# Edge phase rescheduled across the tensor, scalar and vector engines: new stage orders and shorter lags, a split source comparison, split weight casts, and a deeper sums ring

A Trainium2 kernel in raw Bass, reviewed for correctness before it was run.

## The reference

~~~python
import numpy as np
import jax
import jax.numpy as jnp
def _softmax(x, axis=-1):
    return jax.nn.softmax(x, axis=axis)
def _gelu(x):
    return jax.nn.gelu(x, approximate=True)
def _silu(x):
    return jax.nn.silu(x)
def _sigmoid(x):
    return jax.nn.sigmoid(x)
def _layernorm(x, axis=-1, eps=1e-05):
    m = jnp.mean(x, axis=axis, keepdims=True)
    v = jnp.var(x, axis=axis, keepdims=True)
    return (x - m) / jnp.sqrt(v + eps)
def _scatter_add(tgt, idx, src, axis=0):
    return tgt.at[idx].add(src)
def _segment_sum(src, seg, n):
    return jax.ops.segment_sum(src, seg, n)
kernel_name = 'mk_gnn_resnorm_d1_gnn_r32_f2cac2'
def setup_inputs(seed: int=0):
    np.random.seed(seed)
    _w = jnp.asarray
    def _rec_inputs():
        import jax
        import jax.numpy as jnp
        _gk = jax.random.key(seed)
        x = -0.000202 + 1 * jax.random.normal(jax.random.fold_in(_gk, 1), (50000, 256), jnp.float32)
        src = jax.random.randint(jax.random.fold_in(_gk, 2), (50000,), 0, 50000, jnp.int32)
        dst = jnp.minimum((50000 * jax.random.uniform(jax.random.fold_in(_gk, 3), (50000,)) ** 2.0).astype(jnp.int32), 49999)
        _o = jnp.argsort(dst, stable=True)
        src = src[_o]
        dst = dst[_o]
        edge_attr_64 = -5.3897e-05 + 0.999841 * jax.random.normal(jax.random.fold_in(_gk, 12), (50000, 64), jnp.float32)
        edge_weight1 = jax.random.uniform(jax.random.fold_in(_gk, 13), (50000, 1), jnp.float32, 0.0, 0.999998)
        return (x, src, dst, edge_attr_64, edge_weight1)
    x, src, dst, edge_attr_64, edge_weight1 = _rec_inputs()
    def _L0_gnn_setup():
        import jax, jax.numpy as jnp
        import numpy as np
        LOG2 = float(np.log(2.0))
        def ssp(x):
            return jax.nn.softplus(x) - LOG2
        N_ATOMS, N_EDGES, N_HF, N_RBF = (25000, 12500, 256, 64)
        key = jax.random.key(seed)
        ks = jax.random.split(key, 16)
        s = 1.0 / np.sqrt(N_HF)
        sr = 1.0 / np.sqrt(N_RBF)
        return {'x': jax.random.normal(ks[0], (N_ATOMS, N_HF), jnp.float32), 'rbf': jax.random.normal(ks[1], (N_EDGES, N_RBF), jnp.float32), 'dist_cut': jax.random.uniform(ks[2], (N_EDGES, 1), jnp.float32), 'idx_i': jax.random.randint(ks[3], (N_EDGES,), 0, N_ATOMS), 'idx_j': jax.random.randint(ks[4], (N_EDGES,), 0, N_ATOMS), 'W_in2f': jax.random.normal(ks[5], (N_HF, N_HF), jnp.float32) * s, 'Wf1': jax.random.normal(ks[6], (N_RBF, N_HF), jnp.float32) * sr, 'bf1': jnp.zeros((N_HF,), jnp.float32), 'Wf2': jax.random.normal(ks[7], (N_HF, N_HF), jnp.float32) * s, 'bf2': jnp.zeros((N_HF,), jnp.float32), 'Wo1': jax.random.normal(ks[8], (N_HF, N_HF), jnp.float32) * s, 'bo1': jnp.zeros((N_HF,), jnp.float32), 'Wo2': jax.random.normal(ks[9], (N_HF, N_HF), jnp.float32) * s, 'bo2': jnp.zeros((N_HF,), jnp.float32)}
    _L0_gnn_all = _L0_gnn_setup()
    _L0_gnn_in = {k: v for k, v in _L0_gnn_all.items() if k in ('W_in2f', 'Wf1', 'bf1', 'Wf2', 'bf2', 'Wo1', 'bo1', 'Wo2', 'bo2')}
    del _L0_gnn_all
    return {'x': x, 'src': src, 'dst': dst, 'edge_attr_64': edge_attr_64, 'edge_weight1': edge_weight1, 'L0_gnn_W_in2f': _L0_gnn_in['W_in2f'], 'L0_gnn_Wf1': _L0_gnn_in['Wf1'], 'L0_gnn_bf1': _L0_gnn_in['bf1'], 'L0_gnn_Wf2': _L0_gnn_in['Wf2'], 'L0_gnn_bf2': _L0_gnn_in['bf2'], 'L0_gnn_Wo1': _L0_gnn_in['Wo1'], 'L0_gnn_bo1': _L0_gnn_in['bo1'], 'L0_gnn_Wo2': _L0_gnn_in['Wo2'], 'L0_gnn_bo2': _L0_gnn_in['bo2']}
def reference(x, src, dst, edge_attr_64, edge_weight1, L0_gnn_W_in2f, L0_gnn_Wf1, L0_gnn_bf1, L0_gnn_Wf2, L0_gnn_bf2, L0_gnn_Wo1, L0_gnn_bo1, L0_gnn_Wo2, L0_gnn_bo2):
    import jax
    import jax.numpy as jnp
    def _L0_gnn_ref(x, rbf, dist_cut, idx_i, idx_j, W_in2f, Wf1, bf1, Wf2, bf2, Wo1, bo1, Wo2, bo2):
        import jax, jax.numpy as jnp
        import numpy as np
        LOG2 = float(np.log(2.0))
        def ssp(x):
            return jax.nn.softplus(x) - LOG2
        N_ATOMS, N_EDGES, N_HF, N_RBF = (25000, 12500, 256, 64)
        n_atoms = x.shape[0]
        h = x @ W_in2f
        Wij = ssp(rbf @ Wf1 + bf1) @ Wf2 + bf2
        Wij = Wij * dist_cut
        x_ij = h[idx_j] * Wij
        m = jax.ops.segment_sum(x_ij, idx_i, num_segments=n_atoms)
        m = ssp(m @ Wo1 + bo1) @ Wo2 + bo2
        return x + m
    x = _layernorm(x + _L0_gnn_ref(x, edge_attr_64, edge_weight1, src, dst, L0_gnn_W_in2f, L0_gnn_Wf1, L0_gnn_bf1, L0_gnn_Wf2, L0_gnn_bf2, L0_gnn_Wo1, L0_gnn_bo1, L0_gnn_Wo2, L0_gnn_bo2), axis=-1)
    return x
_drawn_inputs = setup_inputs
def setup_inputs(seed=0):
    import zlib
    import numpy as np
    out = dict(_drawn_inputs(seed))
    spreads = {'L0_gnn_bf1': (0.0, 0.8),
     'L0_gnn_bf2': (0.0, 0.509),
     'L0_gnn_bo1': (0.0, 0.336),
     'L0_gnn_bo2': (0.0, 0.1)}
    factors = {}
    for name, (base, spread) in spreads.items():
        noise = np.random.default_rng([zlib.crc32(name.encode()), seed]).standard_normal(out[name].shape)
        drawn = base * np.exp(spread * noise) if base else spread * noise
        out[name] = jnp.asarray(drawn.astype(out[name].dtype))
    for name, factor in factors.items():
        out[name] = (out[name] * factor).astype(out[name].dtype)
    return out
~~~

## The kernel before

This version passed the check below.

~~~python
from contextlib import ExitStack
import concourse.bass as bass
from concourse import mybir
ALU = mybir.AluOpType
ACT = mybir.ActivationFunctionType
F32 = mybir.dt.float32
F32R = mybir.dt.float32r
I32 = mybir.dt.int32
P = 128
R = 4
RING = 12
XRING = 10
ARING = 2
SRING = 2
AHEAD = 22
FIRST_CLEARS = 24
CLEARS_A_STEP = 15
LOG2 = 0.6931471805599453
LN_MAX = 40.0
EPS = 1e-5
class Group:
    def __init__(self, number, parity, nth, rows):
        self.n, self.par, self.nth, self.rows = number, parity, nth, rows
        self.p = rows // R
        self.slot = number % RING
        self.xs = number % XRING
        self.xnth = number // XRING + 1
        self.last = number - RING
def wait(eng, sem, value):
    if isinstance(value, int) and value <= 0:
        return
    eng.wait_ge(sem, value)
def build(nc, t, out):
    N, D = t["x"].shape
    E = N
    G, A = t["edge_attr_64"].shape[:2]
    H = D // P
    ROWS = R * P
    assert D == 2 * P and 2 * A == P and G == -(-E // ROWS) and E % R == 0
    TAIL = E - (G - 1) * ROWS
    def group(n):
        return Group(n, n % 2, n // 2 + 1, ROWS if n < G - 1 else TAIL)
    def run(*stages, before={}):
        for s in range(G + max(lag for _, lag in stages)):
            if s in before:
                before[s]()
            for stage, lag in stages:
                if 0 <= s - lag < G:
                    stage(group(s - lag))
    acc = nc.dram_tensor("acc", [N + R * P, D], F32, kind="Internal").ap()
    with ExitStack() as ctx:
        def sb(name, shape, dt=F32):
            return ctx.enter_context(nc.sbuf_tensor(name, shape, dt))
        def sem(name):
            return ctx.enter_context(nc.semaphore(name))
        pair = [ctx.enter_context(nc.psum_tensor(f"pair{i}", [P, 2, 512], F32)) for i in range(4)]
        bank = [pair[i // 2][:, i % 2] for i in range(8)]
        ident = sb("ident", [P, P])
        later = sb("later", [P, R, P])
        ones_r = sb("ones_r", [P, P], F32R)
        sums = sb("sums", [P, RING, R, D])
        w_in, wf2, wo1 = (sums[:, k // 2, k % 2 * H:(k % 2 + 1) * H] for k in range(3))
        w_in_h, w_in_l, wf2_h, wf2_l, wo1_h, wo1_l = (
            sb(n, [P, H, D], F32R) for n in ("w_in_h", "w_in_l", "wf2_h", "wf2_l", "wo1_h", "wo1_l"))
        wo2_h, wo2_l = w_in_h, w_in_l
        bo1, bo2, wf1, bo2_l = (sums[:, RING - 1, k] for k in range(4))
        bo2_h, ones = sums[:, RING - 2, 0].bitcast(F32R), sums[:, RING - 2, 1, 0:P]
        bo2_l = bo2_l.bitcast(F32R)
        wf1_h = sb("wf1_h", [P, D], F32R)
        wf1_hl = sb("wf1_hl", [P, D], F32R)
        bf1, bf2 = (sb(n, [P, H]) for n in ("bf1", "bf2"))
        neg_bf1 = sb("neg_bf1", [P, H])
        bf1_two = sb("bf1_two", [P, H, 2])
        bias_w = sb("bias_w", [P, H])
        bo2_hl = sb("bo2_hl", [P, D], F32R)
        src_i = sums[:, 2, 0:2].rearrange("p k d -> p (k d)")[:, 0:R * G].bitcast(I32).rearrange("p (r g) -> p r g", r=R)
        src_t, wgt_t = (sb(n, [P, R, G]) for n in ("src_t", "wgt_t"))
        dst_t = sb("dst_t", [P, R, G], I32)
        spare_i = sb("spare_i", [P, 1], I32)
        spare_f = sb("spare_f", [P, R])
        to_spare = sb("to_spare", [P, R, G])
        half = sb("half", [P, 1])
        neg_half = sb("neg_half", [P, R])
        CLEAR = 2
        fill = sb("fill", [P, CLEAR, D])
        attr = sb("attr", [P, ARING, ROWS])
        srcb = sb("srcb", [P, SRING, ROWS], I32)
        xg = sb("xg", [P, XRING, R, D])
        src_ix = [sb(f"src_ix{k}", [P, R], I32) for k in range(RING)]
        x_h, x_l = (sb(n, [P, 2, H, R, P], F32R) for n in ("x_h", "x_l"))
        a_h, a_l = (sb(n, [P, R, P], F32R) for n in ("a_h", "a_l"))
        zs, ssp = (sb(n, [P, H, 512]) for n in ("zs", "ssp"))
        ssp_h, ssp_l = (sb(n, [P, 2, H, R, P], F32R) for n in ("ssp_h", "ssp_l"))
        FROM = [0, 4, 7, 9]
        same = sb("same", [P, 2, R * (R + 1) // 2, P], F32R)
        alike = sb("alike", [P, 2, R])
        move = sb("move", [P, R])
        h_sb, msg = (sb(n, [P, H, 512]) for n in ("h_sb", "msg"))
        msg_h, msg_l = (sb(n, [P, H, R, P], F32R) for n in ("msg_h", "msg_l"))
        m_h, m_l = (sb(n, [P, R, D], F32R) for n in ("m_h", "m_l"))
        MRING, DEPTH, NRING = 4, 3, 4
        m_in = sums[:, 0:MRING]
        res = sums[:, MRING:MRING + DEPTH]
        normed = sums[:, MRING + DEPTH:MRING + DEPTH + NRING]
        x_in = xg
        grown = [zs, h_sb]
        ssp2, ssp2_h, ssp2_l = [ssp, msg], ssp_h, ssp_l
        wo2 = attr[:, G % ARING].rearrange("p (h d) -> p h d", h=H)
        squares = srcb[:].rearrange("p u c -> p (u c)").bitcast(F32).rearrange("p (r d) -> p r d", d=D)
        total, neg_mean, square, veps, rstd = (sb(n, [P, DEPTH, R]) for n in ("total", "neg_mean", "square", "veps", "rstd"))
        dve_own = sem("dve_own")
        dst_in, src_in, wgt_in, tab_made = sem("dst_in"), sem("src_in"), sem("wgt_in"), sem("tab_made")
        bo1_in, fill_made, cleared = sem("bo1_in"), sem("fill_made"), sem("cleared")
        made = sem("made")
        bo2_zero, bo2_in = sem("bo2_zero"), sem("bo2_in")
        wf1_in, w_in_in, b_in, wf2_in, wo1_in, wo2_in = (sem(n) for n in ("wf1_in", "w_in_in", "b_in", "wf2_in", "wo1_in", "wo2_in"))
        w_in_cast, wf2_cast, wo1_cast, wo2_cast = (sem(n) for n in ("w_in_cast", "wf2_cast", "wo1_cast", "wo2_cast"))
        wf1_made, w_in_made, wf2_made, wo1_made, wo2_made = (sem(n) for n in ("wf1_made", "w_in_made", "wf2_made", "wo1_made", "wo2_made"))
        two_made, bias_ps, bias_made = sem("two_made"), sem("bias_ps"), sem("bias_made")
        attr_in = [sem(f"attr_in{u}") for u in range(ARING)]
        srcb_in = [sem(f"srcb_in{u}") for u in range(SRING)]
        xg_in = [sem(f"xg_in{u}") for u in range(XRING)]
        added = sem("added")
        src_ready = sem("src_ready")
        same_ready = sem("same_ready")
        move_ready = sem("move_ready")
        xt_ps = sem("xt_ps")
        xh_sb, xl_sb = sem("xh_sb"), sem("xl_sb")
        ah_sb, al_sb = sem("ah_sb"), sem("al_sb")
        z_ps = sem("z_ps")
        abs_sb, exp_sb, ln_sb, ssp_sb, ssph_sb, sspl_sb = (
            sem(n) for n in ("abs_sb", "exp_sb", "ln_sb", "ssp_sb", "ssph_sb", "sspl_sb"))
        h_ps, w_ps = sem("h_ps"), sem("w_ps")
        h_kept = sem("h_kept")
        msg_sb = sem("msg_sb")
        msgh_sb, msgl_sb = sem("msgh_sb"), sem("msgl_sb")
        m_ps = sem("m_ps")
        mh_sb, ml_sb = sem("mh_sb"), sem("ml_sb")
        y_ps, y_sb = sem("y_ps"), sem("y_sb")
        pool_step = sem("pool_step")
        m_got = [sem(f"m_got{u}") for u in range(MRING)]
        x_got = [sem(f"x_got{u}") for u in range(XRING)]
        mt_ps = sem("mt_ps")
        exp2, ln2, ssp2_sb, ssp2h_sb, ssp2l_sb = (sem(n) for n in ("exp2", "ln2", "ssp2_sb", "ssp2h_sb", "ssp2l_sb"))
        o_ps = sem("o_ps")
        res_sb, mean_sb = sem("res_sb"), sem("mean_sb")
        square_sb, square_dve = sem("square_sb"), sem("square_dve")
        veps_sb = sem("veps_sb")
        rstd_sb, norm_sb = sem("rstd_sb"), sem("norm_sb")
        stored = [sem(f"stored{u}") for u in range(NRING)]
        block = ctx.enter_context(nc.Block())
        CLEARS = N // P // CLEAR
        TABLES = 1 + R
        assert N // P % CLEAR == 0
        CLEAR_REST = len(range(CLEARS * CLEAR * P, N + R * P, CLEAR * P))
        def rows_of(ap, g):
            return ap[bass.ds(g.n * ROWS, g.rows)]
        def xg_count(g):
            return sum(16 * R for n in range(g.xs, g.n + 1, XRING))
        def col(table, r, g):
            return table[0:g.p, r, bass.ds(g.n, 1)]
        @block.sync
        def _(sp):
            def load_attr(n):
                g, u = group(n), n % ARING
                wait(sp, al_sb, n - ARING + 1)
                for k in range(2):
                    sp.dma_start(attr[k * A:(k + 1) * A, u], t["edge_attr_64"][n]).then_inc(attr_in[u], 16)
            def load_src(n):
                g, u = group(n), n % SRING
                wait(sp, same_ready, (n - SRING + 1) * R)
                sp.dma_start(srcb[:, u], t["src_rows"][n].partition_broadcast(P)).then_inc(srcb_in[u], 16)
            sp.dma_start(dst_t[:].rearrange("p r g -> p (r g)"), t["dst"].rearrange("p r g -> p (r g)")).then_inc(dst_in, 16)
            load_attr(0)
            sp.dma_start(bo1, t["L0_gnn_bo1"].partition_broadcast(P)).then_inc(bo1_in, 16)
            sp.dma_start(src_i.rearrange("p r g -> p (r g)"), t["src"].rearrange("p r g -> p (r g)")).then_inc(src_in, 16)
            sp.dma_start(wgt_t[:].rearrange("p r g -> p (r g)"), t["edge_weight1"].rearrange("p r g -> p (r g)")).then_inc(wgt_in, 16)
            load_attr(1)
            load_src(0)
            sp.wait_ge(fill_made, 1)
            clears = 0
            def clear_to(count):
                nonlocal clears
                for c in range(clears, min(count, CLEARS)):
                    sp.dma_start(acc[c * CLEAR * P:(c + 1) * CLEAR * P, :].rearrange("(p k) d -> p (k d)", k=CLEAR), fill[:, 0:CLEAR].rearrange("p k d -> p (k d)")).then_inc(cleared, 16)
                clears = max(clears, min(count, CLEARS))
            clear_to(FIRST_CLEARS)
            for a in range(CLEARS * CLEAR * P, N + R * P, CLEAR * P):
                b = min(a + CLEAR * P, N + R * P)
                sp.dma_start(acc[a:b, :].rearrange("(p k) d -> p (k d)", k=CLEAR), fill[0:(b - a) // CLEAR].rearrange("p k d -> p (k d)")).then_inc(cleared, 16)
            for n in range(2, G + 1):
                if n < G:
                    load_attr(n)
                load_src(n - 1)
                clear_to(FIRST_CLEARS + (n - 1) * CLEARS_A_STEP)
            assert clears == CLEARS
            wait(sp, al_sb, G - ARING + 1)
            sp.dma_start(wo2, t["L0_gnn_Wo2"]).then_inc(wo2_in, 16)
            def fetch_m(g):
                if g.n == 0:
                    sp.wait_ge(added, 16 * R * G)
                wait(sp, mt_ps, (g.n - MRING + 1) * H)
                sp.dma_start(m_in[0:g.p, g.n % MRING].rearrange("p r d -> p (r d)"), rows_of(acc, g).rearrange("(p r) d -> p (r d)", r=R)).then_inc(m_got[g.n % MRING], 16)
            def fetch_x(g):
                if g.n < XRING:
                    sp.wait_ge(xt_ps, 2 * max(n + 1 for n in range(G) if n % XRING == g.xs))
                wait(sp, res_sb, g.n - XRING + 1)
                sp.dma_start(x_in[0:g.p, g.xs].rearrange("p r d -> p (r d)"), rows_of(t["x"], g).rearrange("(p r) d -> p (r d)", r=R)).then_inc(x_got[g.xs], 16)
            def store(g):
                u = g.n % NRING
                sp.wait_ge(norm_sb, g.n + 1)
                sp.dma_start(rows_of(out, g).rearrange("(p r) d -> p (r d)", r=R), normed[0:g.p, u].rearrange("p r d -> p (r d)")).then_inc(stored[u], 16)
            for n in range(G - XRING, G):
                fetch_x(group(n % XRING))
            for s in range(G + 8):
                if s < G:
                    fetch_m(group(s))
                if 8 <= s:
                    store(group(s - 8))
                if XRING <= s - 1 < G:
                    fetch_x(group(s - 1))
            for u in range(NRING):
                sp.wait_ge(stored[u], 16 * len(range(u, G, NRING)))
        @block.gpsimd
        def _(pool):
            pool.memset(ident[:], 0.0).then_inc(pool_step, 1)
            pool.memset(later[:], 1.0).then_inc(pool_step, 1)
            pool.memset(neg_half[:], -0.5).then_inc(made, 1)
            pool.memset(half[:], 0.5).then_inc(made, 1)
            pool.memset(ones, 1.0).then_inc(made, 1)
            pool.memset(bo2, 0.0).then_inc(bo2_zero, 1)
            pool.iota(spare_i[:], [[0, 1]], base=N, channel_multiplier=1).then_inc(made, 1)
            pool.wait_ge(pool_step, 2)
            pool.affine_select(out=ident[:], in_=ident[:], compare_op=ALU.not_equal, fill=1.0, base=0,
                               pattern=[[-1, P]], channel_multiplier=1).then_inc(made, 1)
            pool.affine_select(out=later[:, 0], in_=later[:, 0], compare_op=ALU.is_ge, fill=0.0, base=0,
                               pattern=[[1, P]], channel_multiplier=-1).then_inc(made, 1)
            def gather(r):
                def stage(g):
                    if g.n == 0 and r == 0:
                        pool.wait_ge(dst_in, 16)
                    if r == 0:
                        wait(pool, xt_ps, (g.n - XRING + 1) * 2)
                    pool.indirect_dma_start(xg[0:g.p, g.xs, r], None, t["x"],
                                            bass.IndirectOffsetOnAxis(ap=dst_t[0:g.p, r, g.n:g.n + 1], axis=0)).then_inc(xg_in[g.xs], 16)
                return stage
            def scatter(r):
                def stage(g):
                    if r == 0:
                        if g.n == 0:
                            pool.wait_ge(cleared, 16 * (CLEARS + CLEAR_REST))
                        pool.wait_ge(src_ready, g.n + 1)
                        wait(pool, added, g.n * R * 16)
                    if r % 2 == 0:
                        pool.wait_ge(y_sb, g.n * 2 + r // 2 + 1)
                    pool.indirect_dma_start(acc, bass.IndirectOffsetOnAxis(ap=src_ix[g.slot][0:g.p, r:r + 1], axis=0),
                                            sums[0:g.p, g.slot, r], None, compute_op=ALU.add).then_inc(added, 16)
                return stage
            gathered = 0
            def gather_to(count):
                nonlocal gathered
                while gathered < min(count, G * R):
                    gather(gathered % R)(group(gathered // R))
                    gathered += 1
            gather_to(AHEAD * R)
            for n in range(G):
                for r in range(R):
                    scatter(r)(group(n))
                gather_to(AHEAD * R + (n + 1) * (G - AHEAD) * R // (G - 4))
            def norm(g):
                u = g.n % DEPTH
                pool.wait_ge(square_sb, g.n + 1)
                pool.wait_ge(square_dve, g.n + 1)
                pool.tensor_scalar(veps[0:g.p, u], square[0:g.p, u], 1.0 / D, EPS, ALU.mult, ALU.add).then_inc(veps_sb, 1)
                pool.wait_ge(veps_sb, g.n + 1)
                pool.tensor_tensor(rstd[0:g.p, u], veps[0:g.p, u], neg_half[0:g.p], ALU.pow).then_inc(rstd_sb, 1)
                pool.wait_ge(rstd_sb, g.n + 1)
                wait(pool, stored[g.n % NRING], g.n // NRING * 16)
                for r in range(R):
                    last = pool.tensor_scalar(normed[0:g.p, g.n % NRING, r], res[0:g.p, u, r], neg_mean[0:g.p, u, r:r + 1],
                                              rstd[0:g.p, u, r:r + 1], ALU.add, ALU.mult)
                last.then_inc(norm_sb, 1)
            run((norm, 0))
        @block.tensor
        def _(pe):
            pe.wait_ge(made, 6)
            def filter_bias():
                pe.wait_ge(two_made, 2)
                pe.wait_ge(wf2_in, 16)
                for m in range(H):
                    for k in range(H):
                        last = pe.matmul(bank[5][:, 2 * m:2 * m + 2], wf2[:, k, m * P:(m + 1) * P], bf1_two[:, k], start=k == 0, stop=k == H - 1)
                last.then_inc(bias_ps, 1)
            def three(o, stat_h, stat_l, mov_h, mov_l):
                terms = [ab for sh, sl, mh, ml in zip(stat_h, stat_l, mov_h, mov_l) for ab in ((sh, mh), (sh, ml), (sl, mh))]
                for n, (a, b) in enumerate(terms):
                    last = pe.matmul(o, a, b, start=n == 0, stop=n == len(terms) - 1)
                return last
            def turn_x(q):
                def stage(g):
                    pe.wait_ge(xg_in[g.xs], xg_count(g))
                    wait(pe, xl_sb, (g.n - 1) * 2 + q + 1)
                    for h in range(H):
                        for k in range(2):
                            c = (h * 2 + k) * P
                            last = pe.transpose(bank[q][:, c:c + g.p], xg[0:g.p, g.xs, 2 * q + k, h * P:(h + 1) * P], ident[0:g.p, 0:g.p])
                    last.then_inc(xt_ps, 1)
                return stage
            def filter1(g):
                if g.n == 0:
                    pe.wait_ge(wf1_made, 1)
                pe.wait_ge(al_sb, g.n + 1)
                wait(pe, ssp_sb, g.n * H)
                for h in range(H):
                    o = bank[2 + h][:].rearrange("m (r e) -> m r e", r=R)[:, :, 0:g.p]
                    pe.matmul(o, wf1_hl[:, h * P:(h + 1) * P], a_h[:, :, 0:g.p], start=True, stop=False)
                    last = pe.matmul(o, wf1_hl[:, h * P:(h + 1) * P], a_l[:, :, 0:g.p], start=False, stop=True)
                last.then_inc(z_ps, 1)
            def transposed(m, psum, w_h, w_l, in_h, in_l):
                cols = slice(m * P, (m + 1) * P)
                return three(psum, [w_h[:, k, cols] for k in range(H)], [w_l[:, k, cols] for k in range(H)], in_h, in_l)
            def h_of(m):
                def stage(g):
                    if g.n == 0:
                        pe.wait_ge(w_in_made, 1)
                    if m == 0:
                        pe.wait_ge(xl_sb, g.n * 2 + 2)
                    wait(pe, h_kept, g.n * H + m)
                    transposed(m, bank[4][:].rearrange("f (r e) -> f r e", r=R)[:, :, 0:g.p], w_in_h, w_in_l,
                               [x_h[:, g.par, k, :, 0:g.p] for k in range(H)], [x_l[:, g.par, k, :, 0:g.p] for k in range(H)]).then_inc(h_ps, 1)
                return stage
            def w_of(m):
                def stage(g):
                    if g.n == 0:
                        pe.wait_ge(wf2_made, 1)
                        pe.wait_ge(bias_made, 1)
                    if m == 0:
                        pe.wait_ge(sspl_sb, g.n * H + H)
                    wait(pe, msg_sb, g.n * H + m)
                    transposed(m, bank[5][:].rearrange("f (r e) -> f r e", r=R)[:, :, 0:g.p], wf2_h, wf2_l,
                               [ssp_h[:, g.par, k, :, 0:g.p] for k in range(H)], [ssp_l[:, g.par, k, :, 0:g.p] for k in range(H)]).then_inc(w_ps, 1)
                return stage
            def out1(q):
                def stage(g):
                    if g.n == 0:
                        pe.wait_ge(wo1_made, 1)
                    if q == 0:
                        pe.wait_ge(msgl_sb, g.n * H + H)
                    wait(pe, ml_sb, g.n * R + 2 * q)
                    for k in range(2):
                        last = three(bank[6][0:g.p, k * D:(k + 1) * D],
                                     [msg_h[:, h, 2 * q + k, 0:g.p] for h in range(H)], [msg_l[:, h, 2 * q + k, 0:g.p] for h in range(H)],
                                     [wo1_h[:, h] for h in range(H)], [wo1_l[:, h] for h in range(H)])
                    last.then_inc(m_ps, 1)
                return stage
            def summed(q):
                def stage(g):
                    pe.wait_ge(ml_sb, g.n * R + 2 * q + 2)
                    if q == 0:
                        pe.wait_ge(same_ready, g.n * R + R)
                    wait(pe, y_sb, g.n * 2 + q)
                    for k in range(2):
                        b = 2 * q + k
                        o = bank[7][0:g.p, k * D:(k + 1) * D]
                        for a in range(b + 1):
                            for m in (m_h, m_l):
                                last = pe.matmul(o, same[0:g.p, g.par, FROM[a] + b - a, 0:g.p], m[0:g.p, a],
                                                 start=a == 0 and m is m_h, stop=a == b and m is m_l)
                    last.then_inc(y_ps, 1)
                return stage
            run((w_of(1), 2), (summed(0), 3), (h_of(0), 1), (summed(1), 3), (filter1, 0), (turn_x(0), 0),
                (out1(0), 2), (turn_x(1), 0), (w_of(0), 1), (h_of(1), 1), (out1(1), 2), before={1: filter_bias})
            def turn2(h):
                def stage(g):
                    pe.wait_ge(m_got[g.n % MRING], (g.n // MRING + 1) * 16)
                    wait(pe, ssp2_sb, g.n - 1)
                    for r in range(R):
                        last = pe.transpose(pair[g.par][:, h, r * P:r * P + g.p], m_in[0:g.p, g.n % MRING, r, h * P:(h + 1) * P], ident[0:g.p, 0:g.p])
                    last.then_inc(mt_ps, 1)
                return stage
            def out2(q):
                def stage(g):
                    if g.n == 0:
                        pe.wait_ge(wo2_made, 3)
                    pe.wait_ge(ssp2l_sb, g.n + 1)
                    wait(pe, res_sb, g.n - 1)
                    for k in range(2):
                        r = 2 * q + k
                        o = pair[2 + g.par][0:g.p, q, k * D:(k + 1) * D]
                        pe.matmul(o, ones_r[:, 0:g.p], bo2_hl[:], start=True, stop=False)
                        for h in range(H):
                            for sp2, w in ((ssp2_h, wo2_h), (ssp2_h, wo2_l), (ssp2_l, wo2_h)):
                                last = pe.matmul(o, sp2[:, g.par, h, r, 0:g.p], w[:, h, :], start=False, stop=h == H - 1 and sp2 is ssp2_l)
                    last.then_inc(o_ps, 1)
                return stage
            run((turn2(0), 0), (turn2(1), 0), (out2(0), 2), (out2(1), 2))
        @block.scalar
        def _(act):
            for k in range(2):
                act.dma_start(wf1[k * A:(k + 1) * A, :], t["L0_gnn_Wf1"]).then_inc(wf1_in, 16)
            for b, name in ((bf1, "L0_gnn_bf1"), (bf2, "L0_gnn_bf2")):
                act.dma_start(b[:], t[name]).then_inc(b_in, 16)
            for w, name, got in ((w_in, "L0_gnn_W_in2f", w_in_in), (wf2, "L0_gnn_Wf2", wf2_in), (wo1, "L0_gnn_Wo1", wo1_in)):
                act.dma_start(w, t[name]).then_inc(got, 16)
            act.wait_ge(bo2_zero, 1)
            act.dma_start(bo2[0:2], t["L0_gnn_bo2"].partition_broadcast(2)).then_inc(bo2_in, 16)
            act.preload_act_table_set("natural_log_exp_and_others")
            def weights():
                for w, wh, got, count, done in ((w_in, w_in_h, w_in_in, 16, w_in_cast), (wf2, wf2_h, wf2_in, 16, wf2_cast),
                                                (wo1, wo1_h, wo1_in, 16, wo1_cast)):
                    act.wait_ge(got, count)
                    act.activation(wh[:], w, ACT.Copy).then_inc(done, 1)
            def high(out_, in_, done):
                act.activation(out_, in_, ACT.Copy).then_inc(done, 1)
            def x_high(q):
                def stage(g):
                    act.wait_ge(xt_ps, g.n * 2 + q + 1)
                    wait(act, h_ps, (g.n - 1) * H)
                    high(x_h[:, g.par, :, 2 * q:2 * q + 2, 0:g.p], bank[q][:].rearrange("f (h k e) -> f h k e", h=H, k=2)[:, :, :, 0:g.p], xh_sb)
                return stage
            def a_high(g):
                act.wait_ge(attr_in[g.n % ARING], (g.n // ARING + 1) * 32)
                wait(act, z_ps, g.n)
                high(a_h[:, :, 0:g.p], attr[:, g.n % ARING].rearrange("f (r e) -> f r e", r=R)[:, :, 0:g.p], ah_sb)
            def absolute(h):
                def stage(g):
                    if g.n == 0:
                        act.wait_ge(b_in, 16 * 2)
                    act.wait_ge(z_ps, g.n + 1)
                    wait(act, ssp_sb, (g.n - 1) * H + h + 1)
                    act.activation(zs[:, h], bank[2 + h][:], ACT.Abs, bias=bf1[:, h:h + 1]).then_inc(abs_sb, 1)
                return stage
            def expo(h):
                def stage(g):
                    act.wait_ge(abs_sb, g.n * H + h + 1)
                    act.activation(zs[:, h], zs[:, h], ACT.Exp, scale=-1.0).then_inc(exp_sb, 1)
                return stage
            def loga(h):
                def stage(g):
                    act.wait_ge(exp_sb, g.n * H + h + 1)
                    act.activation(zs[:, h], zs[:, h], ACT.Ln, bias=half[:], scale=0.5).then_inc(ln_sb, 1)
                return stage
            def ssp_high(h):
                def stage(g):
                    act.wait_ge(ssp_sb, g.n * H + h + 1)
                    wait(act, w_ps, (g.n - 1) * H)
                    high(ssp_h[:, g.par, h], ssp[:, h].rearrange("m (r e) -> m r e", r=R), ssph_sb)
                return stage
            def keep_h(m):
                def stage(g):
                    act.wait_ge(h_ps, g.n * H + m + 1)
                    wait(act, msg_sb, (g.n - 1) * H + m + 1)
                    act.activation(h_sb[:, m], bank[4][:], ACT.Copy).then_inc(h_kept, 1)
                return stage
            def msg_high(m):
                def stage(g):
                    act.wait_ge(msg_sb, g.n * H + m + 1)
                    wait(act, m_ps, g.n * 2)
                    high(msg_h[:, m], msg[:, m].rearrange("f (r e) -> f r e", r=R), msgh_sb)
                return stage
            def m_high(q):
                def stage(g):
                    if g.n == 0:
                        act.wait_ge(wgt_in, 16)
                    act.wait_ge(m_ps, g.n * 2 + q + 1)
                    wait(act, y_ps, g.n * 2)
                    for k in range(2):
                        r = 2 * q + k
                        act.activation(m_h[0:g.p, r], bank[6][0:g.p, k * D:(k + 1) * D], ACT.Copy, scale=col(wgt_t, r, g)).then_inc(mh_sb, 1)
                return stage
            def keep_y(q):
                def stage(g):
                    act.wait_ge(y_ps, g.n * 2 + q + 1)
                    wait(act, added, (g.last + 1) * R * 16)
                    act.activation(sums[0:g.p, g.slot, 2 * q:2 * q + 2].rearrange("e k d -> e (k d)"), bank[7][0:g.p], ACT.Copy).then_inc(y_sb, 1)
                return stage
            run((keep_y(0), 4), (msg_high(1), 3), (ssp_high(0), 2), (ssp_high(1), 2), (keep_h(0), 2), (absolute(0), 1),
                (absolute(1), 1), (expo(0), 1), (m_high(0), 3), (keep_y(1), 4), (expo(1), 1), (x_high(0), 1), (loga(0), 1),
                (loga(1), 1), (x_high(1), 1), (keep_h(1), 2), (m_high(1), 3), (a_high, 0), (msg_high(0), 2), before={1: weights})
            act.wait_ge(wo2_in, 16)
            act.wait_ge(h_ps, G * H)
            act.activation(wo2_h[:], wo2, ACT.Copy).then_inc(wo2_cast, 1)
            def expo2(g):
                act.wait_ge(mt_ps, g.n * H + H)
                wait(act, ssp2_sb, g.n - 1)
                act.activation(grown[g.par][:].rearrange("m h n -> m (h n)"), pair[g.par][:].rearrange("m h n -> m (h n)"), ACT.Exp).then_inc(exp2, 1)
            def loga2(g):
                act.wait_ge(exp2, g.n + 1)
                z = grown[g.par][:].rearrange("m h n -> m (h n)")
                act.activation(z, z, ACT.Ln, bias=half[:]).then_inc(ln2, 1)
            def ssp2_high(g):
                act.wait_ge(ssp2_sb, g.n + 1)
                wait(act, o_ps, (g.n - 1) * 2)
                act.activation(ssp2_h[:, g.par].rearrange("m h r e -> m (h r e)"), ssp2[g.par][:].rearrange("m h n -> m (h n)"), ACT.Copy).then_inc(ssp2h_sb, 1)
            def deviation(g):
                u = g.n % DEPTH
                act.wait_ge(mean_sb, g.n + 1)
                wait(act, square_sb, g.n)
                wait(act, veps_sb, g.n - DEPTH + 1)
                for r in range(R - 1):
                    last = act.activation(squares[0:g.p, r], res[0:g.p, u, r], ACT.Square,
                                          bias=neg_mean[0:g.p, u, r:r + 1], accum_out=square[0:g.p, u, r:r + 1])
                last.then_inc(square_sb, 1)
            run((expo2, 0), (ssp2_high, 1), (loga2, 0), (deviation, 3))
        @block.vector
        def _(dve):
            def low(out_, whole, high, done, count=1):
                dve.tensor_tensor(out_, whole, high.bitcast(F32), ALU.subtract).then_inc(done, count)
            dve.wait_ge(bo1_in, 16)
            dve.tensor_scalar(fill[:], bo1.unsqueeze(1).to_broadcast([P, CLEAR, D]), LOG2, None, ALU.subtract).then_inc(fill_made, 1)
            dve.wait_ge(wf1_in, 16 * 2)
            dve.tensor_copy(wf1_h[:], wf1).then_inc(dve_own, 1)
            dve.tensor_copy(wf1_hl[0:A], wf1[0:A]).then_inc(dve_own, 1)
            dve.wait_ge(dve_own, 2)
            low(wf1_hl[A:P], wf1[A:P], wf1_h[A:P], wf1_made)
            def first_weights():
                dve.wait_ge(b_in, 16 * 2)
                for k in range(2):
                    dve.tensor_copy(bf1_two[:, :, k], bf1[:]).then_inc(two_made, 1)
                dve.wait_ge(w_in_cast, 1)
                low(w_in_l[:], w_in, w_in_h[:], w_in_made)
                dve.wait_ge(wf2_cast, 1)
                low(wf2_l[:], wf2, wf2_h[:], wf2_made)
                dve.tensor_scalar(neg_bf1[:], bf1[:], -1.0, None, ALU.mult).then_inc(dve_own, 1)
                dve.wait_ge(bias_ps, 1)
                dve.tensor_tensor(bias_w[:], bf2[:], bank[5][:, 0:2 * H:2], ALU.add).then_inc(bias_made, 1)
                dve.wait_ge(dve_own, 3)
                dve.wait_ge(bias_made, 1)
            def tables():
                dve.wait_ge(wo1_cast, 1)
                low(wo1_l[:], wo1, wo1_h[:], wo1_made)
                dve.wait_ge(src_in, 16)
                dve.tensor_copy(src_t[:], src_i).then_inc(tab_made, 1)
                dve.wait_ge(made, 6)
                for r in range(R):
                    dve.tensor_scalar(spare_f[:, r:r + 1], spare_i[:], float(r * P), None, ALU.add).then_inc(dve_own, 1)
                dve.wait_ge(dve_own, 3 + R)
                dve.wait_ge(tab_made, 1)
                dve.wait_ge(wgt_in, 16)
                for r in range(R):
                    dve.tensor_scalar(to_spare[:, r], src_t[:, r], -1.0, spare_f[:, r:r + 1], ALU.mult, ALU.add).then_inc(tab_made, 1)
                dve.wait_ge(tab_made, TABLES)
            def second_weights():
                dve.tensor_copy(ones_r[:], ones).then_inc(wo2_made, 1)
                dve.wait_ge(bo2_in, 16)
                dve.tensor_copy(bo2_h, bo2).then_inc(dve_own, 1)
                dve.wait_ge(dve_own, 4 + R)
                low(bo2_l, bo2, bo2_h, dve_own)
                dve.wait_ge(dve_own, 5 + R)
                dve.tensor_scalar(bo2, bo2_l.bitcast(F32), ident[:, 1:2], None, ALU.mult).then_inc(dve_own, 1)
                dve.wait_ge(dve_own, 6 + R)
                dve.scalar_tensor_tensor(out=bo2_hl[:], in0=bo2_h.bitcast(F32), scalar=ident[:, 0:1], in1=bo2,
                                         op0=ALU.mult, op1=ALU.add).then_inc(wo2_made, 1)
            def x_low(q):
                def stage(g):
                    dve.wait_ge(xh_sb, g.n * 2 + q + 1)
                    wait(dve, h_ps, (g.n - 1) * H)
                    low(x_l[:, g.par, :, 2 * q:2 * q + 2, 0:g.p], bank[q][:].rearrange("f (h k e) -> f h k e", h=H, k=2)[:, :, :, 0:g.p],
                        x_h[:, g.par, :, 2 * q:2 * q + 2, 0:g.p], xl_sb)
                return stage
            def a_low(g):
                dve.wait_ge(ah_sb, g.n + 1)
                wait(dve, z_ps, g.n)
                low(a_l[:, :, 0:g.p], attr[:, g.n % ARING].rearrange("f (r e) -> f r e", r=R)[:, :, 0:g.p], a_h[:, :, 0:g.p], al_sb)
            def compare(g):
                dve.wait_ge(srcb_in[g.n % SRING], (g.n // SRING + 1) * 16)
                wait(dve, y_ps, (g.n - 1) * 2)
                sources = srcb[0:g.p, g.n % SRING].rearrange("x (r e) -> x r e", r=R)[:, :, 0:g.p]
                for a in range(R):
                    dve.scalar_tensor_tensor(out=same[0:g.p, g.par, FROM[a]:FROM[a] + R - a, 0:g.p], in0=sources[:, a:R],
                                             scalar=col(src_t, a, g), in1=later[0:g.p, 0:R - a, 0:g.p], op0=ALU.is_equal, op1=ALU.mult,
                                             accum_out=alike[0:g.p, g.par, a:a + 1]).then_inc(same_ready, 1)
            def target(g):
                dve.wait_ge(same_ready, g.n * R + R)
                dve.scalar_tensor_tensor(out=move[0:g.p], in0=alike[0:g.p, g.par], scalar=1.0,
                                         in1=to_spare[0:g.p, :, bass.ds(g.n, 1)].squeeze(2), op0=ALU.is_gt, op1=ALU.mult).then_inc(move_ready, 1)
                dve.wait_ge(move_ready, g.n + 1)
                wait(dve, added, (g.last + 1) * R * 16)
                dve.tensor_tensor(src_ix[g.slot][0:g.p], move[0:g.p], src_t[0:g.p, :, bass.ds(g.n, 1)].squeeze(2), ALU.add).then_inc(src_ready, 1)
            def message(m):
                def stage(g):
                    dve.wait_ge(h_kept, g.n * H + m + 1)
                    dve.wait_ge(w_ps, g.n * H + m + 1)
                    wait(dve, msgl_sb, (g.n - 1) * H + m + 1)
                    dve.scalar_tensor_tensor(out=msg[:, m], in0=bank[5][:], scalar=bias_w[:, m:m + 1], in1=h_sb[:, m],
                                             op0=ALU.add, op1=ALU.mult).then_inc(msg_sb, 1)
                return stage
            def msg_low(m):
                def stage(g):
                    dve.wait_ge(msgh_sb, g.n * H + m + 1)
                    wait(dve, m_ps, g.n * 2)
                    low(msg_l[:, m], msg[:, m].rearrange("f (r e) -> f r e", r=R), msg_h[:, m], msgl_sb)
                return stage
            def m_low(q):
                def stage(g):
                    wait(dve, y_ps, g.n * 2)
                    dve.wait_ge(mh_sb, g.n * R + 2 * q + 2)
                    for k in range(2):
                        r = 2 * q + k
                        dve.scalar_tensor_tensor(out=m_l[0:g.p, r], in0=bank[6][0:g.p, k * D:(k + 1) * D], scalar=col(wgt_t, r, g),
                                                 in1=m_h[0:g.p, r].bitcast(F32), op0=ALU.mult, op1=ALU.subtract).then_inc(ml_sb, 1)
                return stage
            def softplus(h):
                def stage(g):
                    dve.wait_ge(ln_sb, g.n * H + h + 1)
                    wait(dve, sspl_sb, (g.n - 1) * H + h + 1)
                    dve.scalar_tensor_tensor(out=ssp[:, h], in0=bank[2 + h][:], scalar=neg_bf1[:, h:h + 1], in1=zs[:, h],
                                             op0=ALU.max, op1=ALU.add).then_inc(ssp_sb, 1)
                return stage
            def ssp_low(h):
                def stage(g):
                    dve.wait_ge(ssph_sb, g.n * H + h + 1)
                    wait(dve, w_ps, (g.n - 1) * H)
                    low(ssp_l[:, g.par, h], ssp[:, h].rearrange("m (r e) -> m r e", r=R), ssp_h[:, g.par, h], sspl_sb)
                return stage
            run((m_low(0), 3), (message(0), 2), (x_low(0), 1), (softplus(0), 1), (softplus(1), 1), (x_low(1), 1),
                (m_low(1), 3), (message(1), 2), (a_low, 0), (msg_low(0), 2), (target, 3), (msg_low(1), 2), (ssp_low(0), 1),
                (ssp_low(1), 1), (compare, 2), before={1: first_weights, 2: tables, 3: second_weights})
            dve.wait_ge(wo2_cast, 1)
            low(wo2_l[:], wo2, wo2_h[:], wo2_made)
            def softplus_2(g):
                dve.wait_ge(ln2, g.n + 1)
                wait(dve, ssp2l_sb, g.n - 1)
                dve.scalar_tensor_tensor(out=ssp2[g.par][:].rearrange("m h n -> m (h n)"), in0=grown[g.par][:].rearrange("m h n -> m (h n)"), scalar=LN_MAX,
                                         in1=pair[g.par][:].rearrange("m h n -> m (h n)"), op0=ALU.min, op1=ALU.max).then_inc(ssp2_sb, 1)
            def ssp2_low(g):
                dve.wait_ge(ssp2h_sb, g.n + 1)
                wait(dve, o_ps, (g.n - 1) * 2)
                low(ssp2_l[:, g.par].rearrange("m h r e -> m (h r e)"), ssp2[g.par][:].rearrange("m h n -> m (h n)"),
                    ssp2_h[:, g.par].rearrange("m h r e -> m (h r e)"), ssp2l_sb)
            def residual(g):
                u = g.n % DEPTH
                dve.wait_ge(x_got[g.xs], g.xnth * 16)
                wait(dve, norm_sb, g.n - DEPTH + 1)
                for r in range(R):
                    if r % 2 == 0:
                        dve.wait_ge(o_ps, g.n * 2 + r // 2 + 1)
                    last = dve.scalar_tensor_tensor(out=res[0:g.p, u, r], in0=x_in[0:g.p, g.xs, r], scalar=2.0,
                                                    in1=pair[2 + g.par][0:g.p, r // 2, (r % 2) * D:(r % 2 + 1) * D],
                                                    op0=ALU.mult, op1=ALU.add, accum_out=total[0:g.p, u, r:r + 1])
                last.then_inc(res_sb, 1)
                dve.wait_ge(res_sb, g.n + 1)
                dve.tensor_scalar(neg_mean[0:g.p, u], total[0:g.p, u], -1.0 / D, None, ALU.mult).then_inc(mean_sb, 1)
            def deviation_last(g):
                u, r = g.n % DEPTH, R - 1
                dve.wait_ge(mean_sb, g.n + 1)
                wait(dve, veps_sb, g.n - DEPTH + 1)
                wait(dve, square_dve, g.n)
                dve.scalar_tensor_tensor(out=squares[0:g.p, r], in0=res[0:g.p, u, r], scalar=neg_mean[0:g.p, u, r:r + 1], in1=res[0:g.p, u, r],
                                         op0=ALU.add, op1=ALU.mult, accum_out=square[0:g.p, u, r:r + 1]).then_inc(square_dve, 1)
            run((ssp2_low, 1), (deviation_last, 3), (softplus_2, 0), (residual, 2))
_OUT = (50000, 256)
def kernel(**inputs):
    import numpy as np
    import concourse.bacc as bacc
    from concourse.bass_utils import run_bass_kernel_spmd
    nc = bacc.Bacc("TRN2", target_bir_lowering=False, num_devices=1)
    arrays, t = {}, {}
    E = inputs["src"].shape[0]
    G = -(-E // (P * R))
    def by_group(a):
        a = np.asarray(a).reshape(E, -1)
        return np.concatenate([a, np.zeros((G * P * R - E, a.shape[1]), a.dtype)]).reshape(G, P, R, -1)
    laid = dict(inputs)
    laid["src_rows"] = by_group(inputs["src"]).transpose(0, 2, 1, 3).reshape(G, R * P)
    for name in ("src", "dst", "edge_weight1"):
        laid[name] = by_group(inputs[name]).reshape(G, P, R).transpose(1, 2, 0)
    laid["edge_attr_64"] = by_group(inputs["edge_attr_64"]).transpose(0, 3, 2, 1).reshape(G, -1, R * P)
    for name in ("W_in2f", "Wf2", "Wo1", "Wo2"):
        w = np.asarray(inputs["L0_gnn_" + name])
        laid["L0_gnn_" + name] = w.reshape(-1, P, w.shape[1]).transpose(1, 0, 2)
    for name in ("bf1", "bf2"):
        laid["L0_gnn_" + name] = np.asarray(inputs["L0_gnn_" + name]).reshape(-1, P).T
    for name, value in laid.items():
        a = np.ascontiguousarray(value)
        arrays[f"in_{name}"] = a
        t[name] = nc.dram_tensor(f"in_{name}", a.shape, mybir.dt.from_np(a.dtype), kind="ExternalInput").ap()
    out = nc.dram_tensor("out_0", _OUT, F32, kind="ExternalOutput").ap()
    build(nc, t, out)
    return run_bass_kernel_spmd(nc, [arrays], core_ids=[0]).results[0]["out_0"]
~~~

## The change

The change shortens the software pipeline of the edge phase. Several of the softplus, message, aggregation and evacuation stages run one step earlier relative to their group, and stages are interleaved so that each engine finds its inputs ready. `compare` becomes four separately scheduled stages, so long vector work no longer sits in one block. The `W_in2f` cast moves ahead of step 0 to suit the earlier schedule, and `RING` grows to 13 so that the earlier `keep_y` still finds a free slot.

~~~diff
--- before.py
+++ after.py
@@ -7,9 +7,9 @@
 F32R = mybir.dt.float32r
 I32 = mybir.dt.int32
 P = 128
 R = 4
-RING = 12
+RING = 13
 XRING = 10
 ARING = 2
 SRING = 2
 AHEAD = 22
@@ -367,10 +367,10 @@
                                 last = pe.matmul(o, same[0:g.p, g.par, FROM[a] + b - a, 0:g.p], m[0:g.p, a],
                                                  start=a == 0 and m is m_h, stop=a == b and m is m_l)
                     last.then_inc(y_ps, 1)
                 return stage
-            run((w_of(1), 2), (summed(0), 3), (h_of(0), 1), (summed(1), 3), (filter1, 0), (turn_x(0), 0),
-                (out1(0), 2), (turn_x(1), 0), (w_of(0), 1), (h_of(1), 1), (out1(1), 2), before={1: filter_bias})
+            run((w_of(1), 2), (h_of(0), 1), (summed(1), 3), (out1(0), 2), (filter1, 0), (out1(1), 2), (turn_x(0), 0),
+                (w_of(0), 1), (turn_x(1), 0), (h_of(1), 1), (summed(0), 2), before={1: filter_bias})
             def turn2(h):
                 def stage(g):
                     pe.wait_ge(m_got[g.n % MRING], (g.n // MRING + 1) * 16)
                     wait(pe, ssp2_sb, g.n - 1)
@@ -404,13 +404,16 @@
                 act.dma_start(w, t[name]).then_inc(got, 16)
             act.wait_ge(bo2_zero, 1)
             act.dma_start(bo2[0:2], t["L0_gnn_bo2"].partition_broadcast(2)).then_inc(bo2_in, 16)
             act.preload_act_table_set("natural_log_exp_and_others")
+            def cast(w, wh, got, done):
+                act.wait_ge(got, 16)
+                act.activation(wh[:], w, ACT.Copy).then_inc(done, 1)
+            def first_weights():
+                cast(w_in, w_in_h, w_in_in, w_in_cast)
             def weights():
-                for w, wh, got, count, done in ((w_in, w_in_h, w_in_in, 16, w_in_cast), (wf2, wf2_h, wf2_in, 16, wf2_cast),
-                                                (wo1, wo1_h, wo1_in, 16, wo1_cast)):
-                    act.wait_ge(got, count)
-                    act.activation(wh[:], w, ACT.Copy).then_inc(done, 1)
+                cast(wf2, wf2_h, wf2_in, wf2_cast)
+                cast(wo1, wo1_h, wo1_in, wo1_cast)
             def high(out_, in_, done):
                 act.activation(out_, in_, ACT.Copy).then_inc(done, 1)
             def x_high(q):
                 def stage(g):
@@ -473,11 +476,11 @@
                     act.wait_ge(y_ps, g.n * 2 + q + 1)
                     wait(act, added, (g.last + 1) * R * 16)
                     act.activation(sums[0:g.p, g.slot, 2 * q:2 * q + 2].rearrange("e k d -> e (k d)"), bank[7][0:g.p], ACT.Copy).then_inc(y_sb, 1)
                 return stage
-            run((keep_y(0), 4), (msg_high(1), 3), (ssp_high(0), 2), (ssp_high(1), 2), (keep_h(0), 2), (absolute(0), 1),
-                (absolute(1), 1), (expo(0), 1), (m_high(0), 3), (keep_y(1), 4), (expo(1), 1), (x_high(0), 1), (loga(0), 1),
-                (loga(1), 1), (x_high(1), 1), (keep_h(1), 2), (m_high(1), 3), (a_high, 0), (msg_high(0), 2), before={1: weights})
+            run((keep_y(0), 3), (ssp_high(0), 1), (ssp_high(1), 1), (a_high, 0), (msg_high(1), 2), (keep_h(0), 1), (keep_y(1), 3),
+                (m_high(0), 2), (absolute(0), 0), (absolute(1), 0), (expo(0), 0), (m_high(1), 2), (x_high(0), 0), (expo(1), 0),
+                (loga(0), 0), (msg_high(0), 1), (x_high(1), 0), (keep_h(1), 1), (loga(1), 0), before={0: first_weights, 1: weights})
             act.wait_ge(wo2_in, 16)
             act.wait_ge(h_ps, G * H)
             act.activation(wo2_h[:], wo2, ACT.Copy).then_inc(wo2_cast, 1)
             def expo2(g):
@@ -561,16 +564,18 @@
             def a_low(g):
                 dve.wait_ge(ah_sb, g.n + 1)
                 wait(dve, z_ps, g.n)
                 low(a_l[:, :, 0:g.p], attr[:, g.n % ARING].rearrange("f (r e) -> f r e", r=R)[:, :, 0:g.p], a_h[:, :, 0:g.p], al_sb)
-            def compare(g):
-                dve.wait_ge(srcb_in[g.n % SRING], (g.n // SRING + 1) * 16)
-                wait(dve, y_ps, (g.n - 1) * 2)
-                sources = srcb[0:g.p, g.n % SRING].rearrange("x (r e) -> x r e", r=R)[:, :, 0:g.p]
-                for a in range(R):
+            def compare(a):
+                def stage(g):
+                    if a == 0:
+                        dve.wait_ge(srcb_in[g.n % SRING], (g.n // SRING + 1) * 16)
+                        wait(dve, y_ps, (g.n - 1) * 2)
+                    sources = srcb[0:g.p, g.n % SRING].rearrange("x (r e) -> x r e", r=R)[:, :, 0:g.p]
                     dve.scalar_tensor_tensor(out=same[0:g.p, g.par, FROM[a]:FROM[a] + R - a, 0:g.p], in0=sources[:, a:R],
                                              scalar=col(src_t, a, g), in1=later[0:g.p, 0:R - a, 0:g.p], op0=ALU.is_equal, op1=ALU.mult,
                                              accum_out=alike[0:g.p, g.par, a:a + 1]).then_inc(same_ready, 1)
+                return stage
             def target(g):
                 dve.wait_ge(same_ready, g.n * R + R)
                 dve.scalar_tensor_tensor(out=move[0:g.p], in0=alike[0:g.p, g.par], scalar=1.0,
                                          in1=to_spare[0:g.p, :, bass.ds(g.n, 1)].squeeze(2), op0=ALU.is_gt, op1=ALU.mult).then_inc(move_ready, 1)
@@ -612,11 +617,11 @@
                     dve.wait_ge(ssph_sb, g.n * H + h + 1)
                     wait(dve, w_ps, (g.n - 1) * H)
                     low(ssp_l[:, g.par, h], ssp[:, h].rearrange("m (r e) -> m r e", r=R), ssp_h[:, g.par, h], sspl_sb)
                 return stage
-            run((m_low(0), 3), (message(0), 2), (x_low(0), 1), (softplus(0), 1), (softplus(1), 1), (x_low(1), 1),
-                (m_low(1), 3), (message(1), 2), (a_low, 0), (msg_low(0), 2), (target, 3), (msg_low(1), 2), (ssp_low(0), 1),
-                (ssp_low(1), 1), (compare, 2), before={1: first_weights, 2: tables, 3: second_weights})
+            run((softplus(1), 1), (message(1), 2), (a_low, 0), (ssp_low(0), 1), (msg_low(1), 2), (ssp_low(1), 1), (target, 2),
+                (compare(0), 1), (compare(1), 1), (m_low(0), 2), (compare(2), 1), (compare(3), 1), (m_low(1), 2), (message(0), 1), (x_low(0), 0),
+                (msg_low(0), 1), (softplus(0), 0), (x_low(1), 0), before={1: first_weights, 2: tables, 3: second_weights})
             dve.wait_ge(wo2_cast, 1)
             low(wo2_l[:], wo2, wo2_h[:], wo2_made)
             def softplus_2(g):
                 dve.wait_ge(ln2, g.n + 1)
~~~

## The check

The check is the build for the chip, then a run in the instruction-level simulator with its race detector on. The run must end, and the outputs must be finite and agree with the reference within bounds. The ways it can end:

A. it passes
B. a data race: two accesses to the same memory (SBUF, PSUM or DRAM) that nothing orders, a PSUM bank conflict among them
C. a semaphore race: a wait that different increments can meet, or an increment or clear that is not ordered with a wait and can change what the wait sees
D. deadlock or hang: instructions wait on each other for ever, whether the build finds the cycle, the simulator stops, or the run times out
E. NaN or inf turns up in an output or on the way
F. wrong values: finite, but they differ from the reference by more than the check allows
G. a read of memory that was never written or still holds another tile's data, or an access out of bounds
H. the build refuses the kernel: no space, an operand or instruction that the hardware rules do not allow, or a check of the builder such as low-precision accumulation
I. the chip stops the program with an error

## The review, before the run

**One-time setup against the new lags (least trust).** `run` calls `before[s]` at the start of step s, and a stage with lag L handles group s-L. The vector engine keeps `before={1: first_weights, 2: tables, 3: second_weights}`, while several consumers moved earlier.

- `(softplus(0), 0)` now runs group 0 in step 0. It reads `scalar=neg_bf1[:, h:h + 1]`. The only writer is `dve.tensor_scalar(neg_bf1[:], bf1[:], -1.0, ...)` in `first_weights`, which this queue issues at step 1. Previously both halves had lag 1, after the setup.
- The stage waits only on `ln_sb >= 1`. Step 0 supplies that: `a_high(0)`, `a_low(0)`, `filter1(0)`, `absolute`, `expo(0)`, `loga(0)` all complete without `first_weights`. The instruction therefore executes and does not block.
- The simulator fills unwritten SBUF with NaN. `max(z, NaN) + zs` puts NaN in `ssp[:, 0]` if max propagates NaN. It then passes through `ssp_h`, `ssp_l`, `w_of` and `message` to the scattered sums.
- `(compare(0), 1)` to `(compare(3), 1)` run group 0 in step 1 and read `col(src_t, a, g)`. `src_t` is first written by `dve.tensor_copy(src_t[:], src_i)` in `tables`, at step 2. The old lag of 2 was exactly late enough. A NaN scalar under `is_equal` gives an all-zero `same` and drops group 0's messages.
- `neg_bf1` also has a read in step 0 and a write in step 1 on one queue, with no completed wait between. A strict detector could name that instead, but later than the read itself.

Other early consumers are safe. `message(0)` at lag 1 needs `bias_w`, made at step 1. `target` at lag 2 follows `tables`. `later` is ordered through `pe.wait_ge(made, 6)`, `z_ps`, the scalar chain and `ln_sb`.

**Increment order.** Shared counters keep the order their waits assume. `softplus(0)` at 0 and `softplus(1)` at 1 give (0,g), (1,g), (0,g+1). The pairs `message`, `msg_high`, `msg_low`, `w_of` and `summed` do the same. The four `compare` stages still add R per group to `same_ready`.

**Deadlock.** Steps 0 to 3 were traced.
- Step 1: `filter1(1)` needs `ssp_sb >= 2` and `al_sb >= 2`. Both come from the head of the vector step.
- Step 2: `out1(1)` for group 0 needs `ml_sb >= 2`. It comes from `m_low(0)`, after `m_high(0)`, after `out1(0)`.
- Step 3: `summed(1)` for group 0 needs `y_sb >= 1`, and `keep_y(0)` is first in the scalar step.
- `filter_bias` needs `two_made`, which `first_weights` issues before its own `bias_ps` wait.

No cycle was found.

**Ring depth.** At step s, `keep_y` needs s-3-13+1 = s-15 groups added; before it was s-4-12+1, the same. `target` needs s-14 both times. The pool gathers 22 groups before its first scatter, and the last needs only `turn_x` of group 11, at step 11, before any slot wait binds.

**Aliases in `sums`.** Biases and `wf1` move to slots 11 and 12, and the weights `w_in`, `wf2` and `wo1` stay in slots 0 and 1. `keep_y(0)` of group 0 waits on `y_ps`, hence on `ml_sb` from step 2, after `w_in` and `wf2` were consumed. `src_i` in slot 2 is read at step 2 and overwritten by group 2. The phase-two views use slots 0 to 10.

**Space.** Thirteen slots take 53,248 bytes per partition. All tensors total about 210,000 against the roughly 208 KiB (212,992 bytes) usable that the Trainium skill gives in "SBUF — State Buffer". It fits.

**PSUM.** Banks 0 to 7 keep their guards: `xl_sb`, `ssp_sb`, `h_kept`, `msg_sb`, `ml_sb`, `y_sb`.

The failure is a never-written operand in the first step. It should surface as NaN in a vector result, or be reported as the unwritten read itself.

Chances: A 0.02, B 0.08, C 0.01, D 0.03, E 0.46, F 0.05, G 0.33, H 0.01, I 0.01.

Forecast: E

## The result

The version read memory that it had not written, or went out of bounds.

~~~text
RuntimeError: Attempt to read data for sbuf tensor neg_bf1 (id: 20) accessed memory that's uninitialized
~~~

## The repair

A later version passed the same check. Against the failing version:

~~~diff
--- before.py
+++ after.py
@@ -405,14 +405,11 @@
             act.wait_ge(bo2_zero, 1)
             act.dma_start(bo2[0:2], t["L0_gnn_bo2"].partition_broadcast(2)).then_inc(bo2_in, 16)
             act.preload_act_table_set("natural_log_exp_and_others")
-            def cast(w, wh, got, done):
-                act.wait_ge(got, 16)
-                act.activation(wh[:], w, ACT.Copy).then_inc(done, 1)
-            def first_weights():
-                cast(w_in, w_in_h, w_in_in, w_in_cast)
             def weights():
-                cast(wf2, wf2_h, wf2_in, wf2_cast)
-                cast(wo1, wo1_h, wo1_in, wo1_cast)
+                for w, wh, got, count, done in ((w_in, w_in_h, w_in_in, 16, w_in_cast), (wf2, wf2_h, wf2_in, 16, wf2_cast),
+                                                (wo1, wo1_h, wo1_in, 16, wo1_cast)):
+                    act.wait_ge(got, count)
+                    act.activation(wh[:], w, ACT.Copy).then_inc(done, 1)
             def high(out_, in_, done):
                 act.activation(out_, in_, ACT.Copy).then_inc(done, 1)
             def x_high(q):
@@ -479,7 +476,7 @@
                 return stage
             run((keep_y(0), 3), (ssp_high(0), 1), (ssp_high(1), 1), (a_high, 0), (msg_high(1), 2), (keep_h(0), 1), (keep_y(1), 3),
                 (m_high(0), 2), (absolute(0), 0), (absolute(1), 0), (expo(0), 0), (m_high(1), 2), (x_high(0), 0), (expo(1), 0),
-                (loga(0), 0), (msg_high(0), 1), (x_high(1), 0), (keep_h(1), 1), (loga(1), 0), before={0: first_weights, 1: weights})
+                (loga(0), 0), (msg_high(0), 1), (x_high(1), 0), (keep_h(1), 1), (loga(1), 0), before={1: weights})
             act.wait_ge(wo2_in, 16)
             act.wait_ge(h_ps, G * H)
             act.activation(wo2_h[:], wo2, ACT.Copy).then_inc(wo2_cast, 1)
@@ -516,19 +513,21 @@
             dve.tensor_copy(wf1_hl[0:A], wf1[0:A]).then_inc(dve_own, 1)
             dve.wait_ge(dve_own, 2)
             low(wf1_hl[A:P], wf1[A:P], wf1_h[A:P], wf1_made)
-            def first_weights():
+            def biases():
                 dve.wait_ge(b_in, 16 * 2)
                 for k in range(2):
                     dve.tensor_copy(bf1_two[:, :, k], bf1[:]).then_inc(two_made, 1)
+                dve.tensor_scalar(neg_bf1[:], bf1[:], -1.0, None, ALU.mult).then_inc(dve_own, 1)
+                dve.wait_ge(dve_own, 3)
+            def first_weights():
                 dve.wait_ge(w_in_cast, 1)
                 low(w_in_l[:], w_in, w_in_h[:], w_in_made)
                 dve.wait_ge(wf2_cast, 1)
                 low(wf2_l[:], wf2, wf2_h[:], wf2_made)
-                dve.tensor_scalar(neg_bf1[:], bf1[:], -1.0, None, ALU.mult).then_inc(dve_own, 1)
                 dve.wait_ge(bias_ps, 1)
                 dve.tensor_tensor(bias_w[:], bf2[:], bank[5][:, 0:2 * H:2], ALU.add).then_inc(bias_made, 1)
-                dve.wait_ge(dve_own, 3)
                 dve.wait_ge(bias_made, 1)
+                tables()
             def tables():
                 dve.wait_ge(wo1_cast, 1)
                 low(wo1_l[:], wo1, wo1_h[:], wo1_made)
@@ -620,7 +619,7 @@
                 return stage
             run((softplus(1), 1), (message(1), 2), (a_low, 0), (ssp_low(0), 1), (msg_low(1), 2), (ssp_low(1), 1), (target, 2),
                 (compare(0), 1), (compare(1), 1), (m_low(0), 2), (compare(2), 1), (compare(3), 1), (m_low(1), 2), (message(0), 1), (x_low(0), 0),
-                (msg_low(0), 1), (softplus(0), 0), (x_low(1), 0), before={1: first_weights, 2: tables, 3: second_weights})
+                (msg_low(0), 1), (softplus(0), 0), (x_low(1), 0), before={0: biases, 1: first_weights, 3: second_weights})
             dve.wait_ge(wo2_cast, 1)
             low(wo2_l[:], wo2, wo2_h[:], wo2_made)
             def softplus_2(g):
~~~

## Which parts matter

Each of these was run through the same check:

- only the part of the repair at lines 482 to 482 (from `(loga(0), 0), (msg_high(0), 1), (x_high(1), 0), (keep_h(1), 1), (loga(`) of the failing version: read memory that it had not written, or went out of bounds, as before
- only the part of the repair at lines 523 to 523 (from `dve.wait_ge(w_in_cast, 1)`) of the failing version: read memory that it had not written, or went out of bounds, as before
- only the part of the repair at lines 527 to 532 (from `dve.tensor_scalar(neg_bf1[:], bf1[:], -1.0, None, ALU.mult).then_inc(d`) of the failing version: read memory that it had not written, or went out of bounds, as before
- the repair without its part at lines 408 to 415 (from `def cast(w, wh, got, done):`) of the failing version: deadlocked ("DeadlockException: Deadlock detected! / simulate(): machine quiescent with 9 timeline(s) still parked — deadlock: /   core 0 I-109: parked on SemWait { wait: SyncWait { sync_type: semaphore, id: 151, ant_name: Some("al_sb"), wait_mode: sem_ge_imm, wait_value: Some(2), wait_reg: None }, receive_overhead_ns: 0 }")
- the repair without its part at lines 527 to 532 (from `dve.tensor_scalar(neg_bf1[:], bf1[:], -1.0, None, ALU.mult).then_inc(d`) of the failing version: read memory that it had not written, or went out of bounds ("RuntimeError: Attempt to read data for sbuf tensor src_t (id: 24) accessed memory that's uninitialized")
- the repair without its part at lines 623 to 623 (from `(msg_low(0), 1), (softplus(0), 0), (x_low(1), 0), before={1: first_wei`) of the failing version: read memory that it had not written, or went out of bounds, as before

## Why

**The fault.** `run` calls `before[s]` at the start of step s, and a stage with lag L handles group s-L. The new vector order gives `(softplus(0), 0)`, so softplus of half 0 for group 0 runs in step 0. It reads `scalar=neg_bf1[:, h:h + 1]`.

The only writer of `neg_bf1` is `dve.tensor_scalar(neg_bf1[:], bf1[:], -1.0, None, ALU.mult)`. It sits inside the vector `first_weights`, which `before={1: first_weights, ...}` places at step 1 of the same queue. The reader is therefore emitted before the writer.

The stage's only effective wait for group 0 is `ln_sb` at 1. Step 0 supplies it through `a_high`, `a_low`, `filter1`, `absolute(0)`, `expo(0)` and `loga(0)`. The instruction executes, and the simulator refuses its operand: "sbuf tensor neg_bf1 ... accessed memory that's uninitialized". Only the two softplus stages read `neg_bf1`, and `softplus(1)` kept lag 1, behind the setup.

**A second fault of the same kind.** The four `compare` stages moved from lag 2 to lag 1 and read `col(src_t, a, g)`. `src_t` is filled by `tables`, which stayed at step 2. By code order group 0 would read it unwritten in step 1. The failing run stops earlier, so it does not show this.

**What the repair does.** On the vector engine three edits work together:
- The new `biases` holds the `bf1_two` copies, the `neg_bf1` write and `dve.wait_ge(dve_own, 3)`.
- `first_weights` ends with `tables()`, so `src_t` is complete in step 1 before any `compare`.
- The `run` line becomes `before={0: biases, 1: first_weights, 3: second_weights}`.

Each producer now comes before its consumer, with a wait between them. This cures the fault; it does not hide it.

**What the partial runs show.**
- Without line 623, `biases` is never called and the first error returns.
- Only lines 527 to 532 drops the sole `neg_bf1` write. Only line 523 still creates nothing at step 0. Both fail as before.
- Without lines 527 to 532 the error moves to `src_t`. There `tables` is called from nowhere, because line 623 has already dropped it from `before`. This proves `src_t` needs `tables`, but does not by itself test step 2 against step 1.

**The scalar part.** Lines 408 to 415 and line 482 put the `W_in2f` cast back with the other two at step 1. Line 482 alone leaves the fault in place.

The repair without lines 408 to 415 deadlocks for its own reason. Line 482 then no longer calls the scalar `first_weights`, and the remaining `weights` casts only `wf2` and `wo1`. Nothing increments `w_in_cast`.

In code order:
1. The vector queue reaches `dve.wait_ge(w_in_cast, 1)` at the start of step 1, ahead of `a_low` for group 1, which makes the second `al_sb` increment.
2. The tensor queue stops in step 1 at `h_of(0)` on `w_in_made`, before `filter1` for group 1.
3. The wait for `al_sb` at 2 that is reached is therefore `load_attr(3)` on the sync queue, where n - ARING + 1 = 2. It waits for the vector queue, which waits for a cast nobody issues.

These two scalar edits must go together, but they do not touch the unwritten read.

**Not settled.** Keeping the whole scalar split with the vector repair was not run; the code shows no reason for it to fail. The new stage orders on the tensor and scalar engines, the `compare` split and `RING = 13` stay in the passing version, so they are not the fault.

## On a chip

Yes, by the code: the read of `neg_bf1` precedes its only write on the vector queue, which the Trainium skill's "PSUM — Partial Sum Buffer" calls strict FIFO. Softplus of group 0, half 0, would use whatever those SBUF bytes held, as would `compare` of group 0 with `src_t`, and nothing in the code would stop the program, so the output would be wrong unless the leftover bytes happened to fit. What SBUF holds at kernel start is not stated in anything shown.

## The review in hindsight

The review named the cause exactly: `softplus(0)` at lag 0 reads `neg_bf1` in step 0, and its only writer is issued in step 1. It also found the matching `src_t` case. The deciding step was to set the step of each one-time setup function beside the new lag of each consumer, then check that `ln_sb` would not hold the reader back.

It chose E at 0.46 over G at 0.33, and the result is G. The step that went wrong is "It should surface as NaN in a vector result", built on "`max(z, NaN) + zs` puts NaN in `ssp[:, 0]` if max propagates NaN". That assumed the instruction would finish and its result be judged, without asking which event comes first.

An operand is read before a result exists. The review had itself established that no write to `neg_bf1` precedes the read. The question was how the kernel fails first, and G covers a read of never-written memory directly. The review's "or be reported as the unwritten read itself" should have been the main forecast.

Its findings on the ring, aliases and space agree with the passing version, which keeps those parts. Its deadlock trace was not put to the test, since the failing run stopped first and the passing version moves the setup.

## What to carry to other kernels

When a software pipeline's lags are shortened, list every one-time setup function with the step at which it runs. For each tensor it writes, compare that step with the first step of every reader under the new lag. Same-queue order helps only if the writer is emitted first, and even then a reader on the vector engine needs a wait that covers the writer's completion, or an explicit drain, because on the chip a vector instruction can read a stale scalar operand that the one before it wrote. A consumer with no semaphore on the setup will not block for it: here it read unwritten memory. When setup is split or moved, change the definitions and the call table together; all three repairs run with one part left out lost a setup call that way, one deadlocking, one reading `src_t` unwritten and one reading `neg_bf1` unwritten.
